# A change to a kernel

A Trainium2 kernel in raw Bass. Each change is traced through the code before it is run; then its result is given, and at the end why.

## The inputs

The reference program's inputs, by name, type and shape:

~~~text
x: float32 [3125, 256]
src: int32 [100000]
dst: int32 [100000]
edge_attr_3: float32 [100000, 3]
edge_attr_4: float32 [100000, 4]
edge_attr_8: float32 [100000, 8]
edge_weight: float32 [100000]
L0_gnn_W6: float32 [256, 256]
L0_gnn_b6: float32 [256]
L0_gnn_W7: float32 [256, 256]
L0_gnn_b7: float32 [256]
L0_gnn_Wp: float32 [256, 256]
L0_gnn_bp: float32 [256]
L1_gnn_w1_s: float32 [64, 64]
L1_gnn_w1_v: float32 [64, 64]
L1_gnn_wsc_s: float32 [64, 64]
L1_gnn_wsc_v: float32 [64, 64]
L1_gnn_w2_s: float32 [128, 64]
L1_gnn_w2_v: float32 [128, 64]
L1_gnn_fc_w1: float32 [8, 64]
L1_gnn_fc_w2: float32 [64, 64]
L1_gnn_fc_w3: float32 [64, 256]
L1_gnn_g_s: float32 [64]
L1_gnn_g_v: float32 [64]
L2_gnn_W: float32 [256, 256]
L2_gnn_a_src: float32 [8, 32]
L2_gnn_a_dst: float32 [8, 32]
L2_gnn_edge_W: float32 [256, 3]
L2_gnn_edge_b: float32 [256]
L2_gnn_bias: float32 [256]
L3_gnn_W: float32 [256, 256]
L3_gnn_b: float32 [256]
~~~

## The kernel

This version passes the check below. Parts that the changes do not touch are left out, as marked.

~~~python
from contextlib import ExitStack
import numpy as np
import concourse.bass as bass
from concourse import mybir
F32, I32, BF16 = mybir.dt.float32, mybir.dt.int32, mybir.dt.bfloat16
ALU, ACT, AX = mybir.AluOpType, mybir.ActivationFunctionType, mybir.AxisListType
def up(n, m):
    return -(-n // m) * m
P = 128
N, E, D = 3125, 100000, 256
NB = -(-N // P)
NPAD = NB * P
# ... lines 13 to 17 left out
H, HD = 8, 32
MUL = 64
NCD = up((E + (P - 1) * NB) // P, 8)
GS = 2
NUS = up((E + (GS * P - 1) * NB) // (GS * P), 16)
NCS = NUS * GS
RD, RS = 8, 16
D_IDX, D_DL, D_W, D_EA, D_ONE, D_DST = 0, 1, 2, 3, 6, 7
NO_DST = 4095.0
S_IDX, S_SL, S_SH, S_EA = 0, 1, 2, 6
TW = D + H
BIG = float(2.0 ** 100)
EPS0, EPS1 = 1e-12, 1e-5
class Signal:
    def __init__(self, sem):
        self.s, self.base = sem, 0
    def n(self, k):
        return self.base + k
    def over(self, k):
        self.base += k
class Slots:
# ... lines 39 to 42 left out
    def n(self, c, ring):
        return self.base[c % ring] + 16 * (c // ring + 1)
    def over(self, items, ring):
        for c in range(items):
            self.base[c % ring] += 16
# ... lines 48 to 55 left out
def program(nc, t, out):
    with ExitStack() as ctx:
# ... lines 58 to 63 left out
        def again(old, count):
            new = Signal(old.s)
            new.over(old.base + count)
# ... lines 67 to 73 left out
        ps = [ctx.enter_context(nc.psum_tensor(f"bank{i}", [P, 512], F32))[:, :] for i in range(8)]
        rec_d_dram, rec_s_dram = dram("rec_d", (P * NCD + PADS, RD)), dram("rec_s", (P * NCS + PADS, RS))
# ... lines 76 to 80 left out
        weights_dram = dram("weights_dram", (NCS, P, D))
        din_dram = dram("din_dram", (NB, P))
        ew_dram = dram("ew_dram", (4, D))
        JD, JS = up(NCD, P) // P, up(NUS, P) // P
        blk_d_dram, blk_s_dram = dram("blk_d_dram", (P, JD), I32), dram("blk_s_dram", (P, JS), I32)
        dl_dram, ea_dram = dram("dl_dram", (NCD, P), BF16), dram("ea_dram", (9, NCD, P), BF16)
        ident, iota = sb("ident", P), sb("iota", P)
        lane = sb("lane", 1)
        rec_d = sb("rec_d_sb", NCD * RD)
        big = sb("big", NCS * RS)
        acc = sb("acc", 2 * NCD * H)
        x = sb("x_res", NB * D)
        norm = sb("norm", max(NCD, NCS))
        idx_s, sl_s = sb("idx_s", NCS, I32), sb("sl_s", NCS)
# ... lines 95 to 97 left out
        ring = sb("ring", 6100)
# ... lines 99 to 101 left out
        recd3 = rec_d.rearrange("p (c r) -> p c r", r=RD)
        recd3i = rec_d.bitcast(I32).rearrange("p (c r) -> p c r", r=RD)
        def cut(buf, at, n, *dims):
            r = buf[:, at:at + n]
            if len(dims) == 2:
                r = r.rearrange("p (a b) -> p a b", a=dims[0])
            if len(dims) == 3:
                r = r.rearrange("p (a b c) -> p a b c", a=dims[0], b=dims[1])
            return r
# ... lines 111 to 122 left out
        def then_v(ins):
            ins.then_inc(v_step.s, 1)
            v_step.over(1)
            v.wait_ge(v_step.s, v_step.n(0))
        def then_a(ins):
            ins.then_inc(a_step.s, 1)
            a_step.over(1)
            a.wait_ge(a_step.s, a_step.n(0))
        met = signal("engines_met")
        def meet():
            for eng in (v, a, pe, g):
                eng.drain().then_inc(met.s, 1)
            for eng in (v, a, pe, g, sp):
                eng.wait_ge(met.s, met.n(4))
            met.over(4)
# ... lines 138 to 180 left out
        stage_s = acc[:, 0:EJ * RS].rearrange("p (j r) -> p j r", r=RS)
# ... lines 182 to 205 left out
        ones, before = small[:, 0:P], small[:, P:2 * P]
# ... lines 207 to 212 left out
        pad_s, pad_d = sl_s[:, 0:NCS], norm[:, 0:NCD]
# ... lines 214 to 219 left out
        def prepare_pool():
            g.iota(iota, [[1, P]], base=0, channel_multiplier=0,
                   allow_small_or_imprecise_dtypes=True).then_inc(made.s, 1)
            g.iota(lane, [[0, 1]], base=0, channel_multiplier=1,
# ... lines 224 to 228 left out
            g.memset(pad_d.rearrange("p (c r) -> p c r", r=RD)[:, :, D_DL], -1.0).then_inc(made.s, 1)
            g.memset(pad_d.rearrange("p (c r) -> p c r", r=RD)[:, :, D_DST], NO_DST).then_inc(made.s, 1)
            g.iota(number_s, [[1, JS]], base=0, channel_multiplier=JS,
                   allow_small_or_imprecise_dtypes=True).then_inc(number_made.s, 1)
            g.iota(number_d, [[1, JD]], base=0, channel_multiplier=JD,
# ... lines 234 to 257 left out
        def prepare_sync():
# ... lines 259 to 265 left out
            sp.dma_start(rec_s_dram[0:P * NCS].rearrange("(p n c) r -> p n (c r)", p=P, n=RS),
                         rows(pad_s, RS, NCS)).then_inc(prefilled.s, 16)
# ... lines 268 to 391 left out
        def count_vector(k, b):
# ... lines 393 to 395 left out
            v.tensor_tensor(cnt_lo[at_b % 2], rows(iota_p, BJ, P), lanes(key_lo[k][:, js], BJ, P), ALU.is_equal)
            v.tensor_tensor(cnt_hi[at_b % 2], rows(iota_p[:, 0:NB], BJ, NB), lanes(key_hi[k][:, js], BJ, NB),
                            ALU.is_equal).then_inc(counted_hot.s, 1)
        def start_vector(k, unit, ends):
# ... lines 400 to 403 left out
            v.drain().then_inc(totals.s, 1)
# ... lines 405 to 410 left out
            then_v(v.tensor_scalar(start, firsts, float(unit), None, ALU.mult))
            v.tensor_tensor(start, start, ps[0][:, 4 * NB:5 * NB], ALU.add).then_inc(start_ready.s, 1)
        def rank_vector(k, b):
# ... lines 414 to 416 left out
            v.tensor_tensor(hot_lo[at_b % 2], rows(iota_p, BJ, P), lanes(key_lo[k][:, js], BJ, P), ALU.is_equal)
            then_v(v.tensor_tensor(hot_hi[at_b % 2], rows(iota_p[:, 0:NB], BJ, NB), lanes(key_hi[k][:, js], BJ, NB),
                                   ALU.is_equal))
            v.tensor_tensor(hot_w[at_b % 2], hot_hi[at_b % 2].rearrange("p j (o k) -> p j o k", o=1)
                            .to_broadcast([P, BJ, 3, NB]),
                            w_part[:, :, js].rearrange("p s (j o) -> p j s o", o=1).to_broadcast([P, BJ, 3, NB]),
                            ALU.mult).then_inc(ranked_hot.s, 1)
            v.wait_ge(bcast_in.s(at_b, 2), bcast_in.n(at_b, 2))
            for q in range(BJ):
                at_q = (at_b % 2) * BJ + q
                ins = v.scalar_tensor_tensor(out=bcast[at_b % 2][:, q, :], in0=bcast[at_b % 2][:, q, :],
                                             scalar=key_f[k][:, b * BJ + q:b * BJ + q + 1], in1=lower_p,
                                             op0=ALU.is_equal, op1=ALU.mult, accum_out=earlier[:, at_q:at_q + 1])
            ins.then_inc(bcast_used.s, 1)
        def rows_vector(k, b, chunks):
# ... lines 432 to 434 left out
            then_v(v.tensor_tensor(picked_rows, hot_hi[at_b % 2],
                                   ps[4][:, 0:BJ * NB].rearrange("p (j k) -> p j k", j=BJ), ALU.mult))
# ... lines 437 to 444 left out
            if padded < BJ:
                n = BJ - padded
                then_v(v.tensor_scalar(place[:, 0:n], iota[:, 0:n], float(P * chunks + b * BJ + padded - EF), pad_lane,
                                       ALU.add, ALU.mult))
                then_v(v.tensor_tensor(place_hi[:, padded:BJ], place_hi[:, padded:BJ], place[:, 0:n], ALU.add))
            v.scalar_tensor_tensor(out=row_of[k][:, js], in0=place_lo, scalar=float(chunks), in1=place_hi,
                                   op0=ALU.mult, op1=ALU.add).then_inc(rows_ready.s, 1)
# ... lines 452 to 459 left out
        def prepare_vector():
# ... lines 461 to 463 left out
            v.drain().then_inc(consts.s, 1)
# ... lines 465 to 468 left out
            v.drain().then_inc(consts.s, 1)
            v.wait_ge(made.s, 2)
            v.tensor_scalar(ident, iota, lane[:, 0:1], None, ALU.is_equal)
            v.tensor_scalar(before, iota, lane[:, 0:1], None, ALU.is_gt)
            v.tensor_scalar(pad_lane, lane, float(P - 1), None, ALU.is_equal)
            v.tensor_scalar(ident_b, iota, lane[:, 0:1], None, ALU.is_equal)
            v.tensor_copy(iota_p, iota)
            then_v(v.tensor_scalar(lower_p, iota, lane[:, 0:1], None, ALU.is_lt))
# ... lines 477 to 482 left out
            field(stage_d[:, :, D_DL], dst_i, 0, P - 1)
# ... lines 484 to 486 left out
            v.drain().then_inc(fields_staged.s, 1)
# ... lines 488 to 502 left out
            start_vector(0, GS * P, ends_s)
            for b in range(NBATCH + 1):
# ... lines 505 to 507 left out
                if b >= 1:
                    rows_vector(0, b - 1, NCS)
# ... lines 510 to 524 left out
            v.drain().then_inc(deg_kept.s, 1)
        o = 0
        rec_b = cut(acc, o, 3 * P, 3, P)
        o += 3 * P
        rec_t = cut(acc, o, 2 * P, 2, P)
        o += 2 * P
        h1 = cut(acc, o, 2 * 512, 2, 512)
        o += 2 * 512
        h2 = cut(acc, o, 2 * 512, 2, 512)
        o += 2 * 512
        RW = 16
        w_out = cut(acc, o, RW * D, RW, D)
        o += RW * D
        fc1 = cut(acc, o, 512, 4, P)
        o += 512
        fc2, fc3 = acc[:, o:o + P], acc[:, o + P:o + P + D]
        o += P + D
        assert o <= DIN
        fc_all = acc[:, o - 512 - P - D:o]
        din_t, din_row = ring[0:NB, 5200:5200 + P], acc[:, DIN:DIN + NPAD]
# ... lines 545 to 552 left out
        NG = NCS // 8
        def mlp_vector():
# ... lines 555 to 557 left out
            then_v(v.tensor_scalar(fc3, fc3, 0.125, None, ALU.mult))
            v.tensor_scalar(fc3[:, 2 * MUL:3 * MUL], fc3[:, 2 * MUL:3 * MUL], 0.5773502691896258, None,
                            ALU.mult).then_inc(fc_scaled.s, 1)
# ... lines 561 to 591 left out
        def mlp_tensor():
            pe.wait_ge(deg_kept.s, 1)
            pe.wait_ge(fc_scaled.s, 1)
            for n in range(8 * NG + 14):
# ... lines 596 to 621 left out
                if 0 <= c < NCS:
# ... lines 623 to 633 left out
        def mlp_scalar():
            for n in range(8 * NG + 14):
# ... lines 636 to 658 left out
                if 0 <= c < NCS:
# ... lines 660 to 665 left out
                    a.mul(w_out[:, c % RW, 0:2 * MUL], ps[5 + c % 3][:, 0:2 * MUL],
# ... lines 667 to 689 left out
        def root_scalar(buf):
            a.wait_ge(var_ready.s, var_ready.n(1))
            a.activation(buf, buf, ACT.Sqrt).then_inc(root_ready.s, 1)
            var_ready.over(1)
        def reciprocal_of_root(buf):
            v.wait_ge(root_ready.s, root_ready.n(1))
            root_ready.over(1)
            then_v(v.reciprocal(buf, buf))
        def layernorm_vector():
# ... lines 699 to 706 left out
            for b in range(NB):
                ins = v.tensor_scalar(x3[:, b, :], x3[:, b, :], mv[:, b, 0:1], rstd[:, b:b + 1],
                                      ALU.subtract, ALU.mult)
            return ins
        def write_table(table, view):
            sp.wait_ge(table_ready.s, table_ready.n(1))
            sp.dma_start(table.rearrange("(b p) k -> p b k", p=P), view).then_inc(table_out.s, 16)
            table_ready.over(1)
            table_out.over(16)
        def load(buf, src):
            sp.dma_start(buf, src).then_inc(weights_in.s, 16)
            weights_in.over(16)
# ... lines 719 to 726 left out
                    ins.then_inc(col_turned.s, 1)
                b = n - 2
                if b >= 0:
                    pe.wait_ge(col_kept.s, col_kept.n(b + 1))
                    if b >= 4:
                        pe.wait_ge(col_ended.s, col_ended.n(b - 3))
                    for k in range(2):
                        ins = pe.matmul(ps[4 + b % 4][:, 0:width], turned[:, b % 4, k * P:(k + 1) * P], weight[:, k, :],
                                        start=(k == 0), stop=(k == 1))
                    ins.then_inc(col_product.s, 1)
        def linear_keep(b):
            a.wait_ge(col_turned.s, col_turned.n(b + 1))
            if b >= 4:
                a.wait_ge(col_product.s, col_product.n(b - 3))
            a.copy(turned[:, b % 4, :], ps[b % 4][:, 0:D]).then_inc(col_kept.s, 1)
        def linear_scalar():
            for b in range(NB):
                linear_keep(b)
        def linear_over():
            for s in (col_turned, col_kept, col_product, col_ended):
                s.over(NB)
        def relu_bias_vector(view, bias):
            for b in range(NB):
                v.wait_ge(col_product.s, col_product.n(b + 1))
                v.tensor_tensor(view[:, b, :], ps[4 + b % 4][:, 0:D], bias, ALU.add).then_inc(col_ended.s, 1)
                v.wait_ge(col_ended.s, col_ended.n(b + 1))
                ins = v.tensor_scalar(view[:, b, :], view[:, b, :], 0.0, None, ALU.max)
            return ins
        x_zeroed, x_in, rec_in = signal("x_zeroed"), signal("x_in"), signal("rec_in")
        hot_made, din_picked, normed = signal("hot_made"), signal("din_picked"), signal("normed")
        norm_squared, norm_rooted = signal("norm_squared"), signal("norm_rooted")
        weighed, summed, added = signal("weighed"), signal("summed"), signal("added")
        RG = 24
        spare = rows(iota.bitcast(BF16), 2, 2 * P)
        gathered = slots("gathered", RG)
        w6, w7, wp = (cut(wts, k * 512, 512, 2, D) for k in range(3))
        b6, b7, bp = (wts[:, 1536 + k * D:1536 + (k + 1) * D] for k in range(3))
# ... lines 764 to 770 stand in the diff
        NT = up(NCD, P) // P
        row_parts = [acc[:, NB * D + k * 3 * NT * P // 2:NB * D + (k + 1) * 3 * NT * P // 2].bitcast(BF16)
                     .rearrange("p (s e) -> p s e", s=3) for k in range(2)]
        row_left = ring[:, 5120:5120 + NT * P]
        rows_turned, rows_split = signal("rows_turned"), signal("rows_split")
        rows_out = [signal(f"rows_out{k}") for k in range(2)]
        row_fields = (D_EA, D_EA + 1, D_EA + 2, D_DL)
        def last_chunk(g_i):
            return min(g_i * P, NCD - P)
        def rows_tensor():
            pe.wait_ge(rec_in.s, 16)
            for f, where in enumerate(row_fields):
                for g_i in range(NT):
                    c0 = last_chunk(g_i)
                    ins = pe.transpose(ps[2 * f + g_i // 4][:, g_i % 4 * P:(g_i % 4 + 1) * P],
                                       recd3[:, c0:c0 + P, where], ident)
                ins.then_inc(rows_turned.s, 1)
        def rows_vector_parts():
            for f in range(4):
                v.wait_ge(rows_turned.s, f + 1)
                if f >= 2:
                    v.wait_ge(rows_out[f % 2].s, 16 * 6)
                part = row_parts[f % 2]
                halves = ((0, 4 * P, ps[2 * f]), (4 * P, NT * P, ps[2 * f + 1]))
                for lo, hi, bank in halves:
                    ins = v.tensor_copy(part[:, 0, lo:hi], bank[:, 0:hi - lo])
                then_v(ins)
                if f < 3:
                    for lo, hi, bank in halves:
                        ins = v.tensor_tensor(row_left[:, lo:hi], bank[:, 0:hi - lo], part[:, 0, lo:hi], ALU.subtract)
                    then_v(ins)
                    then_v(v.tensor_copy(part[:, 1, :], row_left))
                    then_v(v.tensor_tensor(row_left, row_left, part[:, 1, :], ALU.subtract))
                    then_v(v.tensor_copy(part[:, 2, :], row_left))
                v.drain().then_inc(rows_split.s, 1)
        def rows_sync():
            tail = NCD - (NT - 1) * P
            for f in range(4):
                sp.wait_ge(rows_split.s, f + 1)
                for s in range(3 if f < 3 else 1):
                    table = ea_dram[3 * s + f] if f < 3 else dl_dram
                    part = row_parts[f % 2][:, s, :]
                    sp.dma_start(table[0:(NT - 1) * P].rearrange("(g c) e -> c g e", c=P),
                                 part[:, 0:(NT - 1) * P].rearrange("c (g e) -> c g e", e=P)).then_inc(rows_out[f % 2].s, 16)
                    sp.dma_start(table[(NT - 1) * P:NCD], part[P - tail:P, (NT - 1) * P:NT * P]
                                 ).then_inc(rows_out[f % 2].s, 16)
        def first_sync():
            load(w6, two("L0_gnn_W6"))
            load(w7, two("L0_gnn_W7"))
            load(wp, two("L0_gnn_Wp"))
            load(b6, everywhere("L0_gnn_b6", D))
            load(b7, everywhere("L0_gnn_b7", D))
            load(bp, everywhere("L0_gnn_bp", D))
            sp.dma_start(rec_d, by_rank(rec_d_dram)).then_inc(rec_in.s, 16)
            sp.wait_ge(x_zeroed.s, 1)
            sp.dma_start(x3[:, 0:NB - 1, :],
                         t["x"][0:(NB - 1) * P, :].rearrange("(b p) k -> p b k", p=P)).then_inc(x_in.s, 16)
            sp.dma_start(x3[0:LAST, NB - 1, :], t["x"][(NB - 1) * P:N, :]).then_inc(x_in.s, 16)
            write_table(x_table, staged)
            rows_sync()
        def first_pool():
# ... lines 832 to 839 stand in the diff
                ).then_inc(gathered.s(c, RG), 16)
        def first_vector():
            v.memset(x, 0.0).then_inc(x_zeroed.s, 1)
            v.wait_ge(x_in.s, 32)
            v.memset(staged[:, :, D:TW], 0.0)
            then_v(v.tensor_copy(staged[:, :, 0:D], x3))
            v.tensor_copy(staged[:, :, D], deg_s[:, 0:NB]).then_inc(table_ready.s, 1)
            then_v(v.memset(acc0, 0.0))
            v.wait_ge(rec_in.s, 16)
            rows_vector_parts()
            v.wait_ge(din_in.s, 16)
            blk1, blk2 = Numbers(v, regs_v, blk_d_row, NB - 1), Numbers(v, regs_v2, blk_d_row, NB - 1)
            for n in range(NCD + 16):
                c = n - 2
# ... lines 854 to 860 stand in the diff
                if 0 <= c < NCD:
                    i = c // 8
                    if c % 8 == 0:
                        v.wait_ge(hot_made.s, hot_made.n(i + 1))
                        if i >= 1:
                            v.wait_ge(din_picked.s, din_picked.n(i))
                    ins = v.tensor_tensor(picked[:, c % 8, :], dst_hot[i % 3][:, c % 8, :],
                                          acc[:, bass.ds(blk2.at(c) * P + DIN, P)], ALU.mult)
                    if c % 8 == 7:
                        then_v(ins)
                        v.tensor_reduce(din_e, picked, AX.X, ALU.add).then_inc(din_picked.s, 1)
                        v.wait_ge(din_picked.s, din_picked.n(i + 1))
                        for k in range(8 * i, 8 * i + 8):
                            v.wait_ge(gathered.s(k, RG), gathered.n(k, RG))
                        r0, at8 = (8 * i) % RG, root[:, 8 * (i % 2):8 * (i % 2) + 8]
                        then_v(v.tensor_tensor(at8, xg[:, r0:r0 + 8, D], din_e, ALU.mult))
                        v.tensor_scalar(at8, at8, EPS0, None, ALU.add).then_inc(norm_squared.s, 1)
                c = n - 4
                if 0 <= c < NCD and c % 8 == 7:
                    i = c // 8
                    at8 = root[:, 8 * (i % 2):8 * (i % 2) + 8]
                    v.wait_ge(norm_rooted.s, norm_rooted.n(i + 1))
                    then_v(v.reciprocal(at8, at8))
                    v.tensor_tensor(norm[:, 8 * i:8 * i + 8], at8, recd3[:, 8 * i:8 * i + 8, D_W],
# ... lines 885 to 895 stand in the diff
                if 0 <= c < NCD and c % 8 == 7:
                    i = c // 8
                    at8 = root[:, 8 * (i % 2):8 * (i % 2) + 8]
                    a.wait_ge(norm_squared.s, norm_squared.n(i + 1))
# ... lines 900 to 910 stand in the diff
        def first_tensor():
# ... lines 912 to 923 stand in the diff
        first_vector()
# ... lines 925 to 932 stand in the diff
        def h6_vector():
            v.wait_ge(weights_in.s, weights_in.n(0))
            relu_bias_vector(h6, b6).then_inc(table_ready.s, 1)
        pe.wait_ge(weights_in.s, weights_in.n(0))
        linear_tensor(acc0, w6)
        linear_scalar()
        h6_vector()
# ... lines 940 to 980 stand in the diff
        wsc = wts[0:MUL, 128:128 + 2 * MUL]
        w2 = wts[:, 256:256 + 2 * MUL]
        gain_s, gain_v = wts[:, 384:384 + MUL], wts[:, 448:448 + MUL]
        def second_sync():
            sp.wait_ge(table_out.s, table_out.n(0))
            sp.dma_start(big[:, 0:NCS * RS], by_rank(rec_s_dram)).then_inc(rec_in.s, 16)
            load(w1[:, 0:MUL], t["L1_gnn_w1_s"])
            load(w1[:, MUL:2 * MUL], t["L1_gnn_w1_v"])
            load(wsc[:, 0:MUL], t["L1_gnn_wsc_s"])
            load(wsc[:, MUL:2 * MUL], t["L1_gnn_wsc_v"])
            load(w2[:, 0:MUL], t["L1_gnn_w2_s"])
            load(w2[:, MUL:2 * MUL], t["L1_gnn_w2_v"])
            load(gain_s, everywhere("L1_gnn_g_s", MUL))
            load(gain_v, everywhere("L1_gnn_g_v", MUL))
        second_sync()
        gather_pool(hg, h6_table, lambda c: recd3i[:, c, D_IDX:D_IDX + 1], NCD, R2)
# ... lines 997 to 1005 stand in the diff
        linear_scalar()
        then_v(relu_bias_vector(h7, b7))
        linear_over()
        meet()
        def residual_vector():
            for b in range(NB):
                v.wait_ge(col_product.s, col_product.n(b + 1))
                v.tensor_tensor(x3[:, b, :], x3[:, b, :], ps[4 + b % 4][:, 0:D], ALU.add).then_inc(col_ended.s, 1)
                v.wait_ge(col_ended.s, col_ended.n(b + 1))
                ins = v.tensor_tensor(x3[:, b, :], x3[:, b, :], bp, ALU.add)
            then_v(ins)
        linear_tensor(h7, wp)
        linear_scalar()
        residual_vector()
        linear_over()
        layernorm_vector()
        root_scalar(rstd)
        meet()
        acc1 = cut(acc, 0, NB * 512, NB, 512)
        turned1 = cut(ring, 0, 1024, 2, 512)
        neg_sl = norm[:, 0:NCS]
        keys_kept = signal("keys_kept")
        def vector_parts(bank, b):
            for q in range(4):
                part = x3[:, b, 0:MUL] if q == 0 else x3[:, b, MUL + q - 1:4 * MUL:3]
                ins = pe.transpose(bank[0:MUL, q * P:(q + 1) * P], part, ident)
            return ins
        def parts_product(bank, at0, cols, weights):
            for q in range(4):
                w = weights[:, 0:MUL] if q == 0 else weights[:, MUL:2 * MUL]
                ins = pe.matmul(bank[:, at0 + q * MUL:at0 + (q + 1) * MUL], cols[0:MUL, q * P:(q + 1) * P], w,
                                start=True, stop=True)
            return ins
        def y_sync():
            write_table(y_table, acc1[:, :, 0:D])
        def y_tensor():
# ... lines 1042 to 1059 left out
        def y_vector():
            v.wait_ge(rec_in.s, 32)
            v.tensor_copy(idx_s, recs3.bitcast(I32)[:, :, S_IDX])
            then_v(v.tensor_copy(sl_s, recs3[:, :, S_SL]))
            v.tensor_scalar(neg_sl, sl_s, -1.0, None, ALU.mult).then_inc(keys_kept.s, 1)
            for b in range(NB):
                v.wait_ge(col_product.s, col_product.n(b + 1))
                ins = v.tensor_scalar(acc1[:, b, 0:D], ps[2 + b % 2][:, 0:D], 0.125, None, ALU.mult)
                ins.then_inc(col_ended.s, 1)
            v.wait_ge(col_ended.s, col_ended.n(NB))
            v.drain().then_inc(table_ready.s, 1)
# ... lines 1071 to 1098 left out
        def third_sync():
# ... lines 1100 to 1106 left out
            for c in range(NCS):
# ... lines 1108 to 1110 left out
        def vector_part(eng, c):
            m = mid[:, c % 2, :]
            vec = m[:, 0:3 * P].rearrange("p (d s u) -> p d s u", d=3, s=2)
            return eng.tensor_tensor(vec[:, :, 0, :], rows(m[:, 512:576], 3, MUL),
                                     lanes(recs3[:, c, S_SH + 1:S_SH + 4], 3, MUL), ALU.mult)
        def third_pool():
            for n in range(NCS + 6):
                if n < NCS:
# ... lines 1119 to 1125 left out
                if c >= 0 and c % 2:
                    g.wait_ge(dotted.s, c + 1)
                    if c >= 2:
                        g.wait_ge(summed.s, summed.n(c - 1))
                    vector_part(g, c).then_inc(mids_g.s, 1)
        def third_scalar():
            a.wait_ge(keys_kept.s, 1)
            for n in range(NCS + 7):
                c = n - 7
                if c >= 0:
# ... lines 1136 to 1139 left out
                    for d in range(3):
                        ins = a.mul(dots[:, c % 2, d * MUL:(d + 1) * MUL], y[:, (1 + d) * MUL:(2 + d) * MUL],
# ... lines 1142 to 1144 left out
                if 0 <= c < NCS:
                    i, hot = c // 4, oh1[c // 4 % 2]
                    if c % 4 == 0 and i >= 2:
                        a.wait_ge(summed.s, summed.n(4 * i - 4))
                    ins = a.activation(hot[:, c % 4, :], iota, ACT.Abs, bias=neg_sl[:, c:c + 1])
                    if c % 4 == 3:
                        then_a(ins)
                        a.activation(hot, hot, ACT.Relu, bias=1.0, scale=-1.0).then_inc(hot_made.s, 1)
        def third_vector():
            then_v(v.memset(acc, 0.0))
            blk = Numbers(v, regs_v, blk_s_row, NB - 1)
            for n in range(NCS + 3):
                c = n
                if c < NCS:
# ... lines 1159 to 1164 left out
                    if c >= 2:
                        v.wait_ge(summed.s, summed.n(c - 1))
                    v.tensor_tensor(vec[:, :, 1, :], rows(w[:, MUL:2 * MUL], 3, MUL),
                                    slot[:, 2 * MUL:].rearrange("p (d u) -> p d u", d=3), ALU.mult)
                    v.wait_ge(reduced.s, c + 1)
                    v.tensor_tensor(m[:, 448:576], w[:, 2 * MUL:4 * MUL], slot[:, 0:2 * MUL],
                                    ALU.mult).then_inc(dotted.s, 1)
                    v.tensor_tensor(m[:, 384:448], w[:, 0:MUL], slot[:, MUL:2 * MUL],
                                    ALU.mult).then_inc(mixed.s, 1)
# ... lines 1174 to 1177 left out
                if c >= 0 and c % GS == GS - 1:
                    u = c // GS
                    v.wait_ge(summed.s, summed.n(c + 1))
                    if u >= 1:
                        v.wait_ge(added.s, added.n(u))
                    here = acc[:, bass.ds(blk.at(u) * 512, 512)]
                    v.tensor_tensor(here, here, ps[6 + u % 2], ALU.add).then_inc(added.s, 1)
        def third_tensor():
            for c in range(NCS):
                u = c // GS
# ... lines 1188 to 1192 left out
                pe.wait_ge(hot_made.s, hot_made.n(c // 4 + 1))
                if c % GS == 0 and u >= 2:
                    pe.wait_ge(added.s, added.n(u - 1))
                pe.matmul(ps[6 + u % 2], oh1[c // 4 % 2][:, c % 4, :], mid[:, c % 2, 0:512],
                          start=(c % GS == 0), stop=(c % GS == GS - 1)).then_inc(summed.s, 1)
        hot_made.over(NCD // 8)
# ... lines 1199 to 1203 left out
        gathered.over(NCS, RY)
        w_rows_in.over(NCS, W1)
        summed.over(NCS)
        added.over(NUS)
        hot_made.over(NCS // 4)
# ... lines 1209 to 1252 left out
        def output_vector():
            v.tensor_scalar(dn, deg_s[:, NB:2 * NB], 1.0, None, ALU.max).then_inc(var_ready.s, 1)
            reciprocal_of_root(dn)
            then_v(v.tensor_scalar(dn, dn, float(1.0 / np.sqrt(2.0 * MUL)), None, ALU.mult))
            for b in range(NB):
                v.wait_ge(col_product.s, col_product.n(b + 1))
                then_v(v.tensor_scalar(o1[:, b, :], ps[2 + b % 2][:, 0:D], dn[:, b:b + 1], None, ALU.mult))
                v.scalar_tensor_tensor(out=o1[:, b, :], in0=ps[2 + b % 2][:, D:2 * D], scalar=0.125,
                                       in1=o1[:, b, :], op0=ALU.mult, op1=ALU.add).then_inc(col_ended.s, 1)
            v.wait_ge(squared.s, 2 * NB)
            then_v(v.tensor_scalar(ss[:, 0, :], ss[:, 0, :], 1.0 / MUL, EPS1, ALU.mult, ALU.add))
            v.tensor_scalar(ss[:, 1, :], ss[:, 1, :], 1.0 / (3 * MUL), EPS1, ALU.mult,
                            ALU.add).then_inc(var_ready.s, 1)
            reciprocal_of_root(small[:, 50:50 + 2 * NB])
            for b in range(NB):
                ov = o1[:, b, MUL:D].rearrange("p (d u) -> p d u", d=3)
                xv = x3[:, b, MUL:D].rearrange("p (u d) -> p d u", d=3)
                v.scalar_tensor_tensor(out=o1[:, b, 0:MUL], in0=o1[:, b, 0:MUL], scalar=ss[:, 0, b:b + 1],
                                       in1=gain_s, op0=ALU.mult, op1=ALU.mult)
                then_v(v.scalar_tensor_tensor(out=ov, in0=ov, scalar=ss[:, 1, b:b + 1], in1=rows(gain_v, 3, MUL),
                                              op0=ALU.mult, op1=ALU.mult))
# ... lines 1274 to 1285 left out
        alpha, amax = cut(acc, 0, NCD * H, NCD, H), cut(acc, NCD * H, NCD * H, NCD, H)
        source = cut(acc, 0, NB * TW, NB, TW)
# ... lines 1288 to 1303 left out
        first_bc, last_bc = acc[:, 8000:8000 + NCD], acc[:, 9000:9000 + NCD]
        flag0, flag1 = ring[:, 4400:4400 + P], ring[:, 4528:4528 + P]
        dst = recd3[:, :, D_DST]
        off_first, off_last = recd3[:, :, D_W], recd3[:, :, D_EA]
        turn_in, turn_f, turn_b = (recd3[0:H, :, D_EA + k] for k in (1, 2, 3))
        CH = NCD // 2
        fwd, bwd = norm[0:H, 0:NCD], small[0:H, 0:NCD]
# ... lines 1311 to 1315 left out
        def attention_sync():
            sp.wait_ge(ew_out.s, 32)
            sp.wait_ge(rows_out[0].s, 16 * 12)
            sp.wait_ge(rows_out[1].s, 16 * 8)
# ... lines 1320 to 1344 left out
        def attention_scalar():
# ... lines 1346 to 1353 left out
            a.drain().then_inc(table_ready.s, 1)
# ... lines 1355 to 1358 left out
        def attention_vector():
            v.memset(wq[0:96, :], 0.0).then_inc(wexp_zeroed.s, 1)
            then_v(v.memset(amat, 0.0))
            v.tensor_scalar(first_lane, lane, 0.0, None, ALU.is_equal)
            then_v(v.tensor_scalar(last_lane, lane, float(P - 1), None, ALU.is_equal))
            v.tensor_scalar(flag0, lanes(first_lane, 1, P)[:, 0, :], 1.0, None, ALU.mult)
            v.tensor_scalar(flag1, lanes(last_lane, 1, P)[:, 0, :], 1.0, None, ALU.mult)
            v.drain().then_inc(ends_flags.s, 1)
# ... lines 1367 to 1373 left out
            v.drain().then_inc(amat_made.s, 1)
# ... lines 1375 to 1379 left out
            v.drain().then_inc(att_kept.s, 1)
# ... lines 1381 to 1400 left out
        def attention_constants_vector():
# ... lines 1402 to 1404 left out
            v.drain()
            for edges in ea_t:
                ins = v.tensor_scalar(edges, edges, ones_row, None, ALU.add)
            v.drain().then_inc(edges_cleared.s, 1)
            v.wait_ge(ends_kept.s, ends_kept.n(4))
            for away, ends in ((off_first, first_bc), (off_last, last_bc)):
                then_v(v.tensor_tensor(away, dst, ends, ALU.not_equal))
                v.tensor_scalar(away, away, -BIG, None, ALU.mult)
# ... lines 1413 to 1419 left out
            for turn in (turn_in, turn_f, turn_b):
                v.tensor_scalar(turn, turn, -BIG, None, ALU.mult)
            v.tensor_scalar(step, iota, -1.0, lane[:, 0:1], ALU.add, ALU.is_equal)
            then_v(v.tensor_scalar(h_of, iota, lane[:, 0:1], None, ALU.is_equal))
# ... lines 1424 to 1426 left out
            then_v(v.tensor_scalar(step, step, BIG, None, ALU.mult))
            v.drain().then_inc(consts_made.s, 1)
# ... lines 1429 to 1452 left out
        hots_made, heads_done, enc_done = again(mixed, NCS), again(dotted, NCS), again(reduced, NCS)
        made_heads, added_logits, reduced_heads = again(scaled_y, NCS), again(mids_v, NUS), again(mids_g, NUS)
        logits_kept, logits_turned, turns_made = again(rec_turned, NG), again(rec_kept, NG), again(first_done, NG)
        turns_kept, maxed, max_turned = again(first_act, NG), again(second_done, NG), again(second_act, NG)
        picked_ends, max_kept = again(third_done, NCS), again(w_kept, NCS)
        nodes_spread, enc_kept = again(rows_ready, 2 * NBATCH), again(hot_made, 0)
# ... lines 1459 to 1545 left out
        def logits_scalar():
            a.wait_ge(consts_made.s, consts_made.n(1))
            for n in range(NCD + 16):
# ... lines 1549 to 1554 left out
                for i in range(NBT):
# ... lines 1556 to 1568 left out
                    if n == end + 11:
# ... lines 1570 to 1572 left out
                        a.mul(picks[0:parts, 0, :], cmask[0:parts, :], both[0:parts, i % 2, 0:1])
                        a.mul(picks[0:parts, 1, :], cmask[0:parts, :], both[0:parts, i % 2, P - 1:P]
# ... lines 1575 to 1581 left out
        def logits_vector():
            def columns(i):
                v.wait_ge(hot_in.s(i, 3), hot_in.n(i, 3))
                rows_i = hot_n[:, i % 3, 0:in_batch(i) * P]
                v.tensor_scalar(rows_i, rows_i, lane, None, ALU.is_equal).then_inc(hots_made.s, 1)
# ... lines 1587 to 1589 left out
            for n in range(NCD + 16):
                c = n
                if c < NCD:
# ... lines 1593 to 1599 left out
                    v.tensor_tensor(prod2[:, c % 2, :], hd[:, 0:D], enc[:, c % 3, :], ALU.mult
# ... lines 1601 to 1611 left out
                for i in range(NBT):
                    end = min(16 * i + 15, NCD - 1)
                    parts = in_batch(i) * H
                    if n == end + 2:
                        here = alpha[:, 16 * i:end + 1, :]
# ... lines 1617 to 1619 left out
                        then_v(v.tensor_tensor(here, here, reds[:, r0:r0 + parts // H, :], ALU.add))
                        v.scalar_tensor_tensor(out=here, in0=here, scalar=0.2, in1=here, op0=ALU.mult,
# ... lines 1622 to 1640 left out
        gathered.over(NCD, R3)
        hot_made.over(NCD)
        spill.over(NCD, R3)
# ... lines 1644 to 1665 left out
        def weighted_rows(eng, c):
            eng.wait_ge(exps.s, exps.n(c // 4 + 1))
            eng.wait_ge(spill.s(c, RB), spill.n(c, RB))
            if c >= 8:
                eng.wait_ge(summed.s, summed.n(c - 7))
            return eng.tensor_tensor(msg[:, c % 8, 0:D].rearrange("p (h d) -> p h d", h=H),
                                     hs[:, c % RB, :].rearrange("p (h d) -> p h d", h=H),
                                     lanes(msg[:, c % 8, D:TW], H, HD), ALU.mult)
        def sums_pool():
            g.memset(hsrc, 0.0).then_inc(accs_zeroed.s, 1)
        def sums_scalar():
            for n in range(NCD + 6):
                if n < NCD and n % 4 == 0:
                    i, hot = n // 4, oh3[n // 4 % OH3]
                    if i >= OH3:
                        a.wait_ge(summed.s, summed.n(4 * (i - OH3) + 4))
                    for k in range(4):
                        ins = a.activation(hot[:, k, :], iota, ACT.Abs, bias=recd3[:, n + k, D_DL:D_DL + 1], scale=-1.0)
                    then_a(ins)
                    a.activation(hot, hot, ACT.Relu, bias=1.0, scale=-1.0).then_inc(hot_made.s, 1)
                c = n - 6
                if c >= 0 and c % 4 == 3:
                    i = c // 4
                    a.wait_ge(lowered.s, lowered.n(1 if 4 * i + 4 <= CH else 2))
                    if i >= 2:
                        a.wait_ge(summed.s, summed.n(4 * i - 4))
                    a.activation(msg[:, 4 * (i % 2):4 * (i % 2) + 4, D:TW], alpha[:, 4 * i:4 * i + 4, :],
                                 ACT.Exp).then_inc(exps.s, 1)
        def sums_tensor():
# ... lines 1695 to 1707 left out
            for c in range(NCD):
                pe.wait_ge(hot_made.s, hot_made.n(c // 4 + 1))
                pe.wait_ge(msgs_v.s, msgs_v.n(c + 1))
                if c >= 8:
                    pe.wait_ge(added.s, added.n(c - 7))
                pe.matmul(ps[c % 8][:, 0:TW], oh3[c // 4 % OH3][:, c % 4, :], msg[:, c % 8, :],
                          start=True, stop=True).then_inc(summed.s, 1)
        def carry_vector():
# ... lines 1716 to 1721 left out
            v.drain().then_inc(carried.s, 1)
# ... lines 1723 to 1735 left out
        def sums_vector():
            blk = Numbers(v, regs_v, blk_d_row, NB - 1)
            v.wait_ge(accs_zeroed.s, accs_zeroed.n(1))
            for n in range(NCD + 4):
                c = n
                if c < NCD:
                    weighted_rows(v, c).then_inc(msgs_v.s, 1)
                c = n - 4
                if c >= 0:
                    v.wait_ge(summed.s, summed.n(c + 1))
                    if c >= 1:
                        v.wait_ge(added.s, added.n(c))
                    here = big[:, bass.ds(blk.at(c) * TW, TW)]
                    v.tensor_tensor(here, here, ps[c % 8][:, 0:TW], ALU.add).then_inc(added.s, 1)
            v.wait_ge(added.s, added.n(NCD))
        sums_sync()
        sums_pool()
        sums_scalar()
        sums_tensor()
        carry_vector()
        sums_vector()
        summed.over(NCD)
        added.over(NCD)
        meet()
        den = ring[:, 0:NB * H].rearrange("p (b h) -> p b h", h=H)
        def attention_end_vector():
            then_v(v.tensor_scalar(den, hsrc[:, :, D:TW], 1e-10, None, ALU.max))
            then_v(v.reciprocal(den, den))
            for b in range(NB):
                o2 = hsrc[:, b, 0:D]
                v.tensor_tensor(o2.rearrange("p (h d) -> p h d", h=H), o2.rearrange("p (h d) -> p h d", h=H),
                                lanes(den[:, b, :], H, HD), ALU.mult)
                then_v(v.tensor_tensor(x3[:, b, :], x3[:, b, :], bias, ALU.add))
                ins = v.tensor_tensor(x3[:, b, :], x3[:, b, :], o2, ALU.add)
            then_v(ins)
            layernorm_vector()
        attention_end_vector()
        root_scalar(rstd)
        meet()
# ... lines 1775 to 1783 stand in the diff
            reciprocal_of_root(dinv)
            v.wait_ge(weights_in.s, weights_in.n(0))
            for b in range(NB):
                v.wait_ge(col_product.s, col_product.n(b + 1))
                v.tensor_tensor(scaled[:, b, :], ps[4 + b % 4][:, 0:D], b3, ALU.add).then_inc(col_ended.s, 1)
                v.wait_ge(col_ended.s, col_ended.n(b + 1))
                ins = v.tensor_scalar(scaled[:, b, :], scaled[:, b, :], dinv[:, b:b + 1], None, ALU.mult)
            ins.then_inc(table_ready.s, 1)
# ... lines 1792 to 1823 stand in the diff
                                             in1=x3[:, b, :], op0=ALU.mult, op1=ALU.add)
            then_v(ins)
            layernorm_vector()
            v.drain().then_inc(table_ready.s, 1)
        def end_sync():
            sp.wait_ge(table_ready.s, table_ready.n(1))
            sp.dma_start(out[0:(NB - 1) * P, :].rearrange("(b p) k -> p b k", p=P),
                         x3[:, 0:NB - 1, :]).then_inc(stored.s, 16)
            sp.dma_start(out[(NB - 1) * P:N, :], x3[0:LAST, NB - 1, :]).then_inc(stored.s, 16)
            sp.wait_ge(stored.s, 32)
        hot_made.over(NCD // 4)
        load(w3, two("L3_gnn_W"))
        load(b3, everywhere("L3_gnn_b", D))
        pe.wait_ge(weights_in.s, weights_in.n(0))
        linear_tensor(x3, w3)
        root_scalar(dinv)
        linear_scalar()
        scaled_vector()
        linear_over()
        write_table(scaled_table, scaled)
        v.wait_ge(table_out.s, table_out.n(0))
        meet()
        gather_pool(sg, scaled_table, lambda c: idx_s[:, c:c + 1], NCS, R4)
        fourth_vector()
        fourth_tensor()
        end_vector()
        root_scalar(rstd)
        end_sync()
        for eng in (v, a, pe, g):
            eng.wait_ge(stored.s, 32)
class Marks(dict):
    pass
_INS = ['x', 'src', 'dst', 'edge_attr_3', 'edge_attr_4', 'edge_attr_8', 'edge_weight', 'L0_gnn_W6', 'L0_gnn_b6',
        'L0_gnn_W7', 'L0_gnn_b7', 'L0_gnn_Wp', 'L0_gnn_bp', 'L1_gnn_w1_s', 'L1_gnn_w1_v', 'L1_gnn_wsc_s',
        'L1_gnn_wsc_v', 'L1_gnn_w2_s', 'L1_gnn_w2_v', 'L1_gnn_fc_w1', 'L1_gnn_fc_w2', 'L1_gnn_fc_w3', 'L1_gnn_g_s',
        'L1_gnn_g_v', 'L2_gnn_W', 'L2_gnn_a_src', 'L2_gnn_a_dst', 'L2_gnn_edge_W', 'L2_gnn_edge_b', 'L2_gnn_bias',
# ... lines 1860 to 1873 left out
~~~

## The check

Each version is built for the chip and then run in the instruction-level simulator with its race detector on. The run must end, and the outputs must be finite and agree with the reference within bounds. A version can fail by a data race, a semaphore race, a deadlock, NaN or inf, wrong values, a read of memory that it has not written, or a refusal by the build. The simulator fills memory that was never written with NaN and refuses most reads of bytes that still belong to an earlier tile.

## Change 1, to the kernel above

~~~diff
--- before.py
+++ after.py
@@ -764,7 +764,7 @@
         staged = cut(big, 0, NB * TW, NB, TW)
         acc0 = cut(acc, 0, NB * D, NB, D)
         xg = cut(big, NB * TW, RG * TW, RG, TW)
-        onehot = cut(ring, 0, 1024, 8, P)
+        fours = [cut(ring, o, 4 * P, 4, P) for o in (0, 4 * P, 5120)]
         dst_hot = [cut(ring, 1024 * (1 + k), 1024, 8, P) for k in range(3)]
         picked = cut(ring, 4096, 8 * P, 8, P)
         din_e, root = small[:, 0:8], small[:, 16:32]
@@ -832,8 +832,8 @@
             g.wait_ge(table_out.s, table_out.n(0))
             g.wait_ge(rec_in.s, 16)
             for c in range(NCD):
-                if c >= RG:
-                    g.wait_ge(summed.s, summed.n(c - RG + 1))
+                if c >= RG and c % 4 == 0:
+                    g.wait_ge(summed.s, summed.n((c - RG) // 4 + 1))
                 g.indirect_dma_start(
                     out=xg[:, c % RG, :], out_offset=None, in_=x_table,
                     in_offset=bass.IndirectOffsetOnAxis(ap=recd3i[:, c, D_IDX:D_IDX + 1], axis=0)
@@ -854,7 +854,7 @@
                 if 0 <= c < NCD and c % 8 == 0:
                     i = c // 8
                     if i >= 3:
-                        v.wait_ge(weighed.s, weighed.n(8 * i - 16))
+                        v.wait_ge(weighed.s, weighed.n(2 * i - 4))
                     v.tensor_tensor(dst_hot[i % 3], rows(iota, 8, P), lanes(recd3[:, 8 * i:8 * i + 8, D_DL], 8, P),
                                     ALU.is_equal).then_inc(hot_made.s, 1)
                 c = n - 3
@@ -885,11 +885,12 @@
                                     ALU.mult).then_inc(normed.s, 1)
                 c = n - 16
                 if c >= 0:
-                    v.wait_ge(summed.s, summed.n(c + 1))
+                    if c % 4 == 0:
+                        v.wait_ge(summed.s, summed.n(c // 4 + 1))
                     if c >= 1:
                         v.wait_ge(added.s, added.n(c))
                     here = acc[:, bass.ds(blk1.at(c) * D, D)]
-                    v.tensor_tensor(here, here, ps[c % 7][:, 0:D], ALU.add).then_inc(added.s, 1)
+                    v.tensor_tensor(here, here, half_bank(c), ALU.add).then_inc(added.s, 1)
         def first_scalar():
             for n in range(NCD + 12):
                 c = n - 3
@@ -900,11 +901,15 @@
                     a.activation(at8, at8, ACT.Sqrt).then_inc(norm_rooted.s, 1)
                 c = n - 12
                 if c >= 0:
+                    m = c // 4
                     a.wait_ge(normed.s, normed.n(c // 8 + 1))
-                    if c >= 8:
-                        a.wait_ge(summed.s, summed.n(c - 7))
-                    a.mul(onehot[:, c % 8, :], dst_hot[c // 8 % 3][:, c % 8, :],
-                          norm[:, c:c + 1]).then_inc(weighed.s, 1)
+                    if m >= 3 and c % 4 == 0:
+                        a.wait_ge(summed.s, summed.n(m - 2))
+                    ins = a.mul(fours[m % 3][:, c % 4, :], dst_hot[c // 8 % 3][:, c % 8, :], norm[:, c:c + 1])
+                    if c % 4 == 3:
+                        ins.then_inc(weighed.s, 1)
+        def half_bank(c):
+            return ps[c // 4 % 3 * 2 + c % 4 // 2][:, c % 2 * D:c % 2 * D + D]
         def spare_product():
             pe.matmul(ps[7].rearrange("p (o k) -> p o k", o=2), iota[:, 0:P // 2].bitcast(BF16), spare,
                       start=True, stop=True)
@@ -912,12 +917,15 @@
             rows_tensor()
             pe.wait_ge(rows_split.s, 4)
             for c in range(NCD):
+                m = c // 4
                 pe.wait_ge(gathered.s(c, RG), gathered.n(c, RG))
-                pe.wait_ge(weighed.s, weighed.n(c + 1))
-                if c >= 7:
-                    pe.wait_ge(added.s, added.n(c - 6))
-                pe.matmul(ps[c % 7][:, 0:D], onehot[:, c % 8, :], xg[:, c % RG, 0:D],
-                          start=True, stop=True).then_inc(summed.s, 1)
+                if c % 4 == 0:
+                    pe.wait_ge(weighed.s, weighed.n(m + 1))
+                    if m >= 3:
+                        pe.wait_ge(added.s, added.n(4 * (m - 2)))
+                ins = pe.matmul(half_bank(c), fours[m % 3][:, c % 4, :], xg[:, c % RG, 0:D], start=True, stop=True)
+                if c % 4 == 3:
+                    ins.then_inc(summed.s, 1)
                 spare_product()
         first_sync()
         first_pool()
@@ -925,8 +933,8 @@
         first_scalar()
         first_tensor()
         gathered.over(NCD, RG)
-        weighed.over(NCD)
-        summed.over(NCD)
+        weighed.over(NCD // 4)
+        summed.over(NCD // 4)
         added.over(NCD)
         meet()
         h6 = cut(big, 0, NB * D, NB, D)
@@ -940,41 +948,51 @@
         linear_over()
         write_table(h6_table, h6)
         meet()
-        R2 = 12
+        R2 = 20
         hg = cut(ring, 0, R2 * D, R2, D)
-        hot4 = cut(ring, R2 * D, 512, 4, P)
+        hot16 = cut(acc, NB * D, 16 * P, 16, P)
         def gather_pool(slot, table, index, count, ring_len):
             g.wait_ge(table_out.s, table_out.n(0))
             for c in range(count):
-                if c >= ring_len:
-                    g.wait_ge(summed.s, summed.n(c - ring_len + 1))
+                if c >= ring_len and c % 4 == 0:
+                    g.wait_ge(summed.s, summed.n((c - ring_len) // 4 + 1))
                 g.indirect_dma_start(
                     out=slot[:, c % ring_len, :], out_offset=None, in_=table,
                     in_offset=bass.IndirectOffsetOnAxis(ap=index(c), axis=0)).then_inc(gathered.s(c, ring_len), 16)
         def second_vector():
             then_v(v.memset(acc0, 0.0))
+            v.wait_ge(rows_out[0].s, 16 * 12)
+            v.wait_ge(rows_out[1].s, 16 * 8)
             blk = Numbers(v, regs_v, blk_d_row, NB - 1)
-            for n in range(NCD + 2):
+            for n in range(NCD + 8):
                 if n < NCD:
-                    if n >= 4:
-                        v.wait_ge(summed.s, summed.n(n - 3))
-                    v.tensor_scalar(hot4[:, n % 4, :], iota, recd3[:, n, D_DL:D_DL + 1], norm[:, n:n + 1],
-                                    ALU.is_equal, ALU.mult).then_inc(weighed.s, 1)
-                c = n - 2
+                    if n >= 16 and n % 4 == 0:
+                        v.wait_ge(summed.s, summed.n(n // 4 - 3))
+                    ins = v.tensor_scalar(hot16[:, n % 16, :], iota, recd3[:, n, D_DL:D_DL + 1], norm[:, n:n + 1],
+                                          ALU.is_equal, ALU.mult)
+                    if n % 4 == 3:
+                        ins.then_inc(weighed.s, 1)
+                c = n - 8
                 if c >= 0:
-                    v.wait_ge(summed.s, summed.n(c + 1))
+                    if c % 4 == 0:
+                        v.wait_ge(summed.s, summed.n(c // 4 + 1))
                     if c >= 1:
-                        v.wait_ge(added.s, added.n(c))
+                        v.drain()
                     here = acc[:, bass.ds(blk.at(c) * D, D)]
-                    v.tensor_tensor(here, here, ps[c % 7][:, 0:D], ALU.add).then_inc(added.s, 1)
+                    ins = v.tensor_tensor(here, here, half_bank(c), ALU.add)
+                    if c % 4 == 3:
+                        ins.then_inc(added.s, 1)
         def second_tensor():
             for c in range(NCD):
+                m = c // 4
                 pe.wait_ge(gathered.s(c, R2), gathered.n(c, R2))
-                pe.wait_ge(weighed.s, weighed.n(c + 1))
-                if c >= 7:
-                    pe.wait_ge(added.s, added.n(c - 6))
-                pe.matmul(ps[c % 7][:, 0:D], hot4[:, c % 4, :], hg[:, c % R2, :],
-                          start=True, stop=True).then_inc(summed.s, 1)
+                if c % 4 == 0:
+                    pe.wait_ge(weighed.s, weighed.n(m + 1))
+                    if m >= 3:
+                        pe.wait_ge(added.s, added.n(m - 2))
+                ins = pe.matmul(half_bank(c), hot16[:, c % 16, :], hg[:, c % R2, :], start=True, stop=True)
+                if c % 4 == 3:
+                    ins.then_inc(summed.s, 1)
                 spare_product()
         recs3 = cut(big, 0, NCS * RS, NCS, RS)
         w1 = wts[0:MUL, 0:2 * MUL]
@@ -997,9 +1015,9 @@
         second_vector()
         second_tensor()
         gathered.over(NCD, R2)
-        weighed.over(NCD)
-        summed.over(NCD)
-        added.over(NCD)
+        weighed.over(NCD // 4)
+        summed.over(NCD // 4)
+        added.over(NCD // 4)
         meet()
         h7 = acc0
         linear_tensor(acc0, w7)
@@ -1775,9 +1793,9 @@
         w3, b3 = cut(wts, 0, 512, 2, D), wts[:, 512:512 + D]
         dinv = small[:, 0:NB]
         scaled = cut(big, 0, NB * D, NB, D)
-        R4 = 12
+        R4 = 20
         sg = cut(ring, 0, R4 * D, R4, D)
-        oh4 = cut(ring, R4 * D, 4 * P, 4, P)
+        oh16 = cut(acc, NB * D, 16 * P, 16, P)
         stored = signal("stored")
         def scaled_vector():
             v.tensor_scalar(dinv, deg_d[:, NB:2 * NB], 1.0, None, ALU.add).then_inc(var_ready.s, 1)
@@ -1792,32 +1810,39 @@
             then_v(v.memset(acc0, 0.0))
         def fourth_vector():
             blk = Numbers(v, regs_v, blk_s_row, NB - 1)
-            for n in range(NCS + 3):
+            for n in range(NCS + 8):
                 if n < NCS:
-                    if n >= 4:
-                        v.wait_ge(summed.s, summed.n(n - 3))
-                    v.tensor_scalar(oh4[:, n % 4, :], iota, sl_s[:, n:n + 1], None, ALU.is_equal
-                                    ).then_inc(hot_made.s, 1)
-                c = n - 3
+                    if n >= 16 and n % 4 == 0:
+                        v.wait_ge(summed.s, summed.n(n // 4 - 3))
+                    ins = v.tensor_scalar(oh16[:, n % 16, :], iota, sl_s[:, n:n + 1], None, ALU.is_equal)
+                    if n % 4 == 3:
+                        ins.then_inc(hot_made.s, 1)
+                c = n - 8
                 if c >= 0 and c % GS == GS - 1:
-                    u = c // GS
-                    v.wait_ge(summed.s, summed.n(c + 1))
+                    m, u = c // 4, c // GS
+                    if u % 2 == 0:
+                        v.wait_ge(summed.s, summed.n(m + 1))
                     if u >= 1:
-                        v.wait_ge(added.s, added.n(u))
+                        v.drain()
                     here = acc[:, bass.ds(blk.at(u) * D, D)]
-                    v.tensor_tensor(here, here, ps[3 + u % 4][:, 0:D], ALU.add).then_inc(added.s, 1)
+                    ins = v.tensor_tensor(here, here, ps[m % 7][:, u % 2 * D:u % 2 * D + D], ALU.add)
+                    if u % 2 == 1:
+                        ins.then_inc(added.s, 1)
         def fourth_tensor():
             for c in range(NCS):
-                u = c // GS
-                pe.wait_ge(hot_made.s, hot_made.n(c + 1))
+                m, u = c // 4, c // GS
                 pe.wait_ge(gathered.s(c, R4), gathered.n(c, R4))
-                if c % GS == 0 and u >= 4:
-                    pe.wait_ge(added.s, added.n(u - 3))
-                pe.matmul(ps[3 + u % 4][:, 0:D], oh4[:, c % 4, :], sg[:, c % R4, :],
-                          start=(c % GS == 0), stop=(c % GS == GS - 1)).then_inc(summed.s, 1)
+                if c % 4 == 0:
+                    pe.wait_ge(hot_made.s, hot_made.n(m + 1))
+                    if m >= 7:
+                        pe.wait_ge(added.s, added.n(m - 6))
+                ins = pe.matmul(ps[m % 7][:, u % 2 * D:u % 2 * D + D], oh16[:, c % 16, :], sg[:, c % R4, :],
+                                start=(c % GS == 0), stop=(c % GS == GS - 1))
+                if c % 4 == 3:
+                    ins.then_inc(summed.s, 1)
                 spare_product()
         def end_vector():
-            v.wait_ge(added.s, added.n(NUS))
+            v.wait_ge(added.s, added.n(NUS // 2))
             for b in range(NB):
                 then_v(v.tensor_tensor(acc0[:, b, :], acc0[:, b, :], scaled[:, b, :], ALU.add))
                 ins = v.scalar_tensor_tensor(out=x3[:, b, :], in0=acc0[:, b, :], scalar=dinv[:, b:b + 1],
~~~

### Trace

1. Hunks in the diff's order.
 - `onehot` (ring 0..1024) becomes `fours`, at ring 0, 512 and 5120.
 - `first_pool` waits on `summed` once per four chunks.
 - `dst_hot` reuse waits on `weighed.n(2 * i - 4)`.
 - The first add reads `half_bank(c)`; `added` still counts chunks.
 - `first_scalar` increments `weighed` once per four. `half_bank` is new: banks 0..5, two halves each.
 - `first_tensor` increments `summed` per four and waits on `added.n(4 * (m - 2))`. The `over` calls follow.
 - Layer two: R2 = 20, `hot16` in acc at NB*D, all three counters per four, `v.drain()` instead of a wait on `added`.
 - Layer four: R4 = 20, `oh16` in acc, banks `m % 7`, counters per four.

2. Sizes. NB = 25. 103175 // 128 = 806, so NCD = 808 and NCD // 4 = 202. 106375 // 256 = 415, so NUS = 416, NCS = 832, NCS // 4 = 208. 808 and 832 both divide by 8, so no partial group of four loses its increment.

3. `fours` against its neighbours. They take 0..512, 512..1024 and 5120..5632. `dst_hot` takes 1024..4096 and `picked` 4096..5120. `row_left` is ring 5120..6016, so `fours[2]` overlaps it. Could ACT write it while `rows_vector_parts` uses it? ACT writes it first at c = 8, after `a.wait_ge(normed.s, normed.n(2))`. The vector engine increments `normed` in its loop, after `rows_vector_parts()`, whose last use is `then_v(v.tensor_copy(part[:, 2, :], row_left))`, which waits. Ordered. `din_t` at 5200 was already overwritten by `row_left`.

4. Reuse in layer one.
 - ACT, m = 3, c = 12: waits on `summed.n(1)`, so group 0's matmuls are done before `fours[0]` is rewritten.
 - Vector, i = 3: `weighed.n(2)` means chunks 0..7, the whole of `dst_hot[0]`. For i = 100, n(196) covers chunks up to 783, and block 97 ends at 783.
 - Pool, c = 24: `summed.n(1)`. Chunks 25..27 reuse slots 1..3 of the same finished group. The vector read of `xg[..., D]` comes before `normed`, `weighed` and that `summed`.

5. Does the increment on the last of four cover the first three? For PE, the Trainium skill (TensorE) states that matmuls complete in program order. For ACT and vector, the skill calls their queues strict FIFO and says an engine-attached update fires on completion. PE waits on `gathered` separately for every chunk.

6. PSUM in layer one. c = 0..3 use bank 0 left, bank 0 right, bank 1 left, bank 1 right; m = 1 uses banks 2 and 3, m = 2 banks 4 and 5, m = 3 returns to 0 and 1. PE at m = 3 waits on `added.n(4)`, i.e. adds 0..3. At m = 201 it waits on 796, chunks 0..795, and group 198 ends at 795. The vector engine reads a group only after `summed.n(c // 4 + 1)`, so PE has left both banks: no collision. `spare_product` stays in bank 7, outside `half_bank`.

7. Does the second `start=True` in a bank damage the first half? The Trainium skill (PSUM) says `first_mm` clears bits and not data over the bank. Each layer-one matmul is a complete group, so nothing accumulates after the clear and the left half keeps its data.

8. Deadlock in layer one. Vector at n = 16 needs `summed.n(1)`: chunks 0..3 weighed, needing `normed.n(1)`, done at vector n = 11. At n = 28 (c = 12) it needs group 3: chunks 12..15, `normed.n(2)` from n = 19, `fours[0]` free by `summed.n(1)`, and banks free by `added.n(4)`, given at n = 19. A middle case: n = 8i+12 needs ACT through its n = 8i+11, which includes the square root of block i, fed by `norm_squared` at vector n = 8i+10. The gather wait at n = 8i+10 needs chunk 8i+7, which needs `summed` 2i-4; that group needs 8i-28 adds, and 8i-6 were issued. For `dst_hot` at n = 8i+2, ACT needs `normed` i-2, given at n = 8i-13. The last add is c = 807 at n = 823. No cycle.

9. Layer two memory. `hg` ends at ring 5120, inside 6100. The `meet()` after `write_table(h6_table, h6)` separates it from the earlier ring users, and `gather_pool` comes after that meet. `hot16` is acc 6400..8448 and overlaps both `row_parts` (6400..7744 and 7744..9088), which SP DMAs read. Can those DMAs still be in flight? Meet has SP wait but does not itself await those transfers. The new `v.wait_ge(rows_out[0].s, 16 * 12)` and `16 * 8` do: f = 0 and 2 give 6 + 6, f = 1 and 3 give 6 + 2. Those are full totals, so every transfer has landed. PE reads `hot16` only after `weighed`.

10. Layer two loops. n = 16 waits on `summed.n(1)`, freeing slots 0..3. c = 0 at n = 8 waits on `summed.n(1)`; hot chunks 0..3 were made by n = 3. PE at m = 3 waits on `added.n(1)`, group 0, given at n = 11; the vector engine's need for group 3 comes at n = 20. Gather c = 20 waits on `summed.n(1)`. End: n = 815, c = 807, group 201, `added` 202, matching `over(NCD // 4)`.

11. Is the read-modify-write of one acc block safe without the wait on `added`? Consecutive chunks may name one block. `v.drain()` stands directly before each add with c >= 1, after the hot write. The Trainium skill (PSUM) says a drain instruction waits for the engine to go fully idle, so add c - 1 has landed. The implicit DRAIN that VectorE's page warns about is a different thing. The first add is behind `then_v(v.memset(acc0, 0.0))`. `meet()` drains the vector engine before `linear_tensor(acc0, w7)`.

12. Layer four. `oh16` takes acc 6400..8448 and `sg` ring 0..5120. Both start after the `meet()` following `v.wait_ge(table_out.s, ...)`, so attention's users and `den` are finished on the engines. For c = 0..3, u = 0 fills the left half of bank 0 (c = 0 start, c = 1 stop), then u = 1 the right. The first group is complete before the second start, so cleared bits harm no open sum. PE at m = 7 waits on `added.n(1)`, group 0. Vector c = 1 at n = 9 waits on `summed.n(1)`, hots made by n = 3. Final `added` is 208 = `NUS // 2`. `end_vector` waits for that, and drains order the adds.

13. Counters across layers. `weighed.over` and `summed.over` use 202 in layers one and two; `added.over` is 808 in layer one (per chunk) and 202 in two. The third and attention phases still increment per chunk and read `n()` from the corrected bases. `hot_made` in layer one still counts 101, matching `over(NCD // 8)`. Layer four's `hot_made` has no later printed reader. `gathered` has 24 slots and rings of 20 fit; `over(NCD, R2)` matches. `gather_pool` appears in print only for layers two and four, both per four.

14. Names and operands. `half_bank` is defined before `first_vector()` is called. Each add has one PSUM input. The dynamic acc index stays within NB - 1 blocks, below 6400, away from `hot16`. Persistent buffers in left-out lines cannot be placed from print.

15. Weighing. No printed fault was found. The riskiest new access is `hot16` over `row_parts`, closed by the two `rows_out` waits; next is the drained accumulate, closed by `v.drain()` before each add. The residual risk is a race or semaphore complaint around those. The forecast is a pass.

Verdict before the run: it passes the check (chance of passing: 87 in 100).

### Result

The version passed the check. It also gave the right result on a Trainium2 chip.

## Why change 1 passed

A near version failed with a data race:

~~~text
RaceCondition: Single-core race (core 0)
WRITE(acc) without proper synchronization with prior op READ(acc) that updates rows_out0 to 112, but this WRITE only waited on rows_out0 >= 96. The prior op is SDMA packets on HWDGE queue of SP (qSPDynamicHW) engines 0,1,2,3,4,5,6,7,8,9,10,11,12,13,14,15 (#400 on engine 0).
Prior Instruction I-26518 :  SP DMACopy wait:S[rows_split]>=3 out=[dt.bfloat16@ea_dram_set+206848:[[128, 128], [16384, 6], [1, 128]]] in=[dt.bfloat16@acc_set+12800:[[25856, 128], [128, 6], [1, 128]]] queue=qSPDynamicHW mode=Copy oob_is_err=True cce_op=AluOpType.bypass single_packet=False ant_dge_precooked=True  update:S[rows_out0]+=16
[cut]
~~~

From that version to this one:

~~~diff
--- before.py
+++ after.py
@@ -962,4 +962,6 @@
         def second_vector():
             then_v(v.memset(acc0, 0.0))
+            v.wait_ge(rows_out[0].s, 16 * 12)
+            v.wait_ge(rows_out[1].s, 16 * 8)
             blk = Numbers(v, regs_v, blk_d_row, NB - 1)
             for n in range(NCD + 8):
~~~

The place most easily broken is `hot16 = cut(acc, NB * D, 16 * P, 16, P)`. It puts layer two's one-hots at acc floats 6400 to 8448, over `row_parts` (6400 to 7744 and 7744 to 9088), which the SP DMAs of `rows_sync` may still be storing to DRAM.

The near version lacked the two waits. Its message shows an SP DMA reading bf16 `acc_set+12800`, that is float 6400, after `rows_split>=3`. This is the first store of field f = 2: six stores of f = 0 bring `rows_out0` to 96, and this one to 112. The vector engine had waited only to 96, from `16 * 6` in `rows_vector_parts`. The message does not name the writer; likely it is the first `hot16` write, since the memset of `acc0` stops at 6400.

This version waits for `16 * 12` (6 + 6 stores) and `16 * 8` (6 + 2). The rule is the DMA page's: data is settled only at the full semaphore count. The `meet()` drains v, a, pe and g, and does not wait for these stores. In the kernel before the change `hot4` lay in `ring`, so layer two did not write `row_parts`.

The trace in hindsight. The forecast was right. Step 9 decided it: it found the overlap, saw that `meet()` does not await the stores, and counted both totals correctly.

One false step, 13: "The third and attention phases still increment per chunk". `summed` does, but `added` in `third_vector` rises once per GS = 2 chunks (`added.over(NUS)`), and `hot_made` once per four in `third_scalar` and in `sums_scalar`. Each `over` of these counters whose increments are printed agrees with its count, so the conclusion stands.

Steps 12 and 14 rested partly on left-out lines: other users of acc and ring before layer four, and where persistent buffers lie. The pass settles those doubts for the simulator, and the right result on the chip agrees.

To carry over. When a scratch buffer moves into memory that earlier DMAs read, and nothing else yet shows the writing engine that they are complete, count every DMA that increments their semaphores and, as here, wait for the full total before the first write. An engine meeting that drains only compute queues does not by itself cover those DMAs when SP issued them.
